# A change to a kernel

A Trainium2 kernel in Tile for eight cores. Each change is traced through the code before it is run; then its result is given, and at the end why.

## The inputs

From the reference program:

~~~python
kernel_name = 'mk_prb_d1_jaxref_r8_0d6f52'
_drawn_inputs = setup_float32
def setup_float32(seed: int=0):
    np.random.seed(seed)
    _w = jnp.asarray
    def _L0_attn_setup():
        import jax, jax.numpy as jnp
        import numpy as np
        DIM_IN, DIM_K, DIM_V, N_QUERY = (128, 128, 128, 8)
        def _kaiming_uniform(key, shape):
            fan_in = shape[-2] if len(shape) > 1 else shape[-1]
            gain = 1.0 / np.sqrt(3.0)
            bound = gain * np.sqrt(3.0 / fan_in)
            return jax.random.uniform(key, shape, jnp.float32, -bound, bound)
        key = jax.random.key(0)
        kx, kq, kk, kv, ko = jax.random.split(key, 5)
        x = jax.random.normal(kx, (4, 256, DIM_IN), dtype=jnp.float32)
        proj_q = _kaiming_uniform(kq, (N_QUERY, DIM_IN, DIM_K))
        proj_k = _kaiming_uniform(kk, (DIM_IN, DIM_K))
        proj_v = _kaiming_uniform(kv, (DIM_IN, DIM_V))
        proj_o = _kaiming_uniform(ko, (N_QUERY, DIM_IN, DIM_V))
        return {'x': x, 'proj_q': proj_q, 'proj_k': proj_k, 'proj_v': proj_v, 'proj_o': proj_o}
    _L0_attn_in = _L0_attn_setup()
    def _L0_ffn_setup():
        import jax, jax.numpy as jnp
        import numpy as np
        A, M, H = (4, 128, 128)
        E, N = (8, 512)
        key = jax.random.key(0)
        kx, k1, k2 = jax.random.split(key, 3)
        x = jax.random.normal(kx, (A, M, H), dtype=jnp.float32)
        w1 = jax.random.normal(k1, (E, H, N), dtype=jnp.float32) * 0.02
        w2 = jax.random.normal(k2, (E, N, H), dtype=jnp.float32) * 0.02
        return {'x': x, 'w1': w1, 'w2': w2}
    _L0_ffn_in = _L0_ffn_setup()
    _d = {'L0_attn_x': _L0_attn_in['x'], 'L0_attn_proj_q': _L0_attn_in['proj_q'], 'L0_attn_proj_k': _L0_attn_in['proj_k'], 'L0_attn_proj_v': _L0_attn_in['proj_v'], 'L0_attn_proj_o': _L0_attn_in['proj_o'], 'L0_ffn_w1': _L0_ffn_in['w1'], 'L0_ffn_w2': _L0_ffn_in['w2']}
    _x0 = _d['L0_attn_x']
    _d['L0_attn_x'] = jax.random.normal(jax.random.fold_in(jax.random.key(0), 1), (8, 1024, 128), dtype=_x0.dtype)
    del _x0
    return _d
def setup_float32(seed=0):
    import zlib
    import numpy as np
    out = dict(_drawn_inputs(seed))
    spreads = {}
    factors = {}
    for name, (base, spread) in spreads.items():
        noise = np.random.default_rng([zlib.crc32(name.encode()), seed]).standard_normal(out[name].shape)
        drawn = base * np.exp(spread * noise) if base else spread * noise
        out[name] = jnp.asarray(drawn.astype(out[name].dtype))
    for name, factor in factors.items():
        out[name] = (out[name] * factor).astype(out[name].dtype)
    return out
def setup_inputs():
    return {k: jnp.asarray(v).astype(jnp.bfloat16) for k, v in setup_float32(0).items()}
~~~

## The kernel

This version passes the check below.

~~~python
from contextlib import ExitStack
import concourse.bass as bass
from concourse import mybir
from concourse.libnrt import PhysicalAddress, get_dma_mask_from_physical, logical_to_physical_core_id
from concourse.masks import make_identity
BF = mybir.dt.bfloat16
F32 = mybir.dt.float32
ACT = mybir.ActivationFunctionType
ALU = mybir.AluOpType
ET = mybir.EngineType
CORES = ("core_a", "core_b", "hbm")
NH = 8
NB = 8
CB = 2
NC = 5
CQ = CB * 128
SHIFT = 50.0
LIMIT = 110.0 ** 2
AX = mybir.AxisListType.X
GROUP = [list(range(8))]
def input_shard_spec():
    return {
        "L0_attn_x": (CORES, None, None),
        "L0_ffn_w1": (CORES, None, None),
        "L0_ffn_w2": (CORES, None, None),
    }
def kernel(tc, ins, outs):
    nc = tc.nc
    x = ins["L0_attn_x"][0].rearrange("(p j) d -> p j d", j=NB)
    wq, wk = ins["L0_attn_proj_q"], ins["L0_attn_proj_k"]
    wv, wo = ins["L0_attn_proj_v"], ins["L0_attn_proj_o"]
    w1, w2 = ins["L0_ffn_w1"][0], ins["L0_ffn_w2"][0]
    out = outs[0][:, :, :].rearrange("r (p j) d -> p r (j d)", j=NB)
    x_last = ins["L0_attn_x"][0].rearrange("(h i j) d -> i h j d", h=2, j=NB)
    out_last = outs[0][:, :, :].rearrange("r (h i j) d -> i r h (j d)", h=2, j=NB)
    with ExitStack() as ctx:
        const = ctx.enter_context(tc.sbuf_pool(name="const", bufs=1))
        ptp = ctx.enter_context(tc.sbuf_pool(name="ptp", bufs=4))
        small = ctx.enter_context(tc.sbuf_pool(name="small", bufs=4))
        ring = ctx.enter_context(tc.psum_pool(name="ring", bufs=1))
        def ctile(shape, dt, name):
            return const.tile(shape, dt, name=name)
        xt = ctile([128, NB, 128], BF, "xt")
        wk_t = ctile([128, 128], BF, "wk_t")
        wv_t = ctile([128, 128], BF, "wv_t")
        wo_t = ctile([128, 4, 2, 128], BF, "wo_t")
        wq_t = ctile([128, NH, 128], BF, "wq_t")
        w1_t = ctile([128, 512], BF, "w1_t")
        w2_t = ctile([128, 4, 128], BF, "w2_t")
        wor = wo[:, :, :].rearrange("(a two) d v -> a (two d) v", two=2).rearrange("a (p e) v -> p a e v", e=2)
        wqr = wq[:, :, :].rearrange("h d k -> d h k")
        nc.sync.dma_start(out=xt[:, 0:4], in_=x[:, 0:4])
        nc.scalar.dma_start(out=xt[:, 4:6], in_=x[:, 4:6])
        for e in range(2):
            nc.gpsimd.dma_start(out=xt[64 * e:64 * e + 64, 6:8], in_=x_last[:, :, 6 + e])
        nc.sync.dma_start(out=wo_t[:], in_=wor)
        nc.scalar.dma_start(out=wv_t[:], in_=wv[:, :])
        nc.scalar.preload_act_table_set("natural_log_exp_and_others")
        nc.sync.dma_start(out=wk_t[:], in_=wk[:, :])
        nc.sync.dma_start(out=wq_t[:, 0:4], in_=wqr[:, 0:4])
        nc.sync.dma_start(out=wq_t[:, 4:8], in_=wqr[:, 4:8])
        nc.sync.dma_start(out=w1_t[:], in_=w1[:, :])
        nc.sync.dma_start(out=w2_t[:], in_=w2[:, :].rearrange("(c n) h -> n c h", n=128))
        warm = ctile([128, 512], BF, "warm")
        nc.vector.memset(warm[:], 0.0)
        eps_t = ctile([128, 1], F32, "eps_t")
        nc.vector.memset(eps_t[:], 1e-5)
        ident = ctile([128, 128], BF, "ident")
        make_identity(nc, ident[:])
        va = ctile([128, NB, NH, 130], BF, "va")
        nc.gpsimd.memset(va[:, :, :, 128:129], 1.0)
        ones = ctile([128, 1], BF, "ones")
        nc.vector.memset(ones[:], 1.0)
        mean_w = ctile([128, 1], BF, "mean_w")
        nc.vector.memset(mean_w[:], 1.0 / 512)
        xn = ctile([128, NB, 128], BF, "xn")
        xnT = ctile([128, NB, 128], BF, "xnT")
        xnTf = xnT[:].rearrange("p j t -> p (j t)")
        kT = ctile([128, NB, 128], BF, "kT")
        qT = ctile([128, NH, 1024], BF, "qT")
        sq = ctile([128, NH, 1024], BF, "sq")
        sqk = ctile([128, 1024], BF, "sqk")
        safe = ctile([128, 4], F32, "safe")
        good = ctile([128, 1], mybir.dt.int32, "good")
        xbar = ctile([128, 1], BF, "xbar")
        nkbar = ctile([128, 1], F32, "nkbar")
        yacc = ctile([128, NB, 128], F32, "yacc")
        yout = ctile([128, NB, 128], BF, "yout")
        every = ctile([128, 3, 8, CQ], BF, "every")
        every_last = ctile([64, 2, 8, CQ], BF, "every_last")
        woT = ctile([128, 1152], BF, "woT")
        bw = ctile([128, NH, 128], BF, "bw")
        ge = ctile([128, 128], BF, "ge")
        gall = ctile([128, 8, 128], BF, "gall")
        g_t = ctile([128, 128], BF, "g_t")
        def slot(dt=F32):
            turn[0] += 1
            tag = f"slot{turn[0] % 3}"
            return ring.tile([128, 1024], dt, name=tag, tag=tag)
        def acc_slot(dt=F32):
            turn[1] += 1
            tag = f"acc{turn[1] % 2}"
            return ring.tile([128, 512 if dt == F32 else 1024], dt, name=tag, tag=tag)
        turn = [0, 0]
        def flat(ap):
            return ap.rearrange("p a b -> p (a b)")
        cc = ctx.enter_context(tc.collective(replica_groups=GROUP, shared_outs=[gall[:], every[:], every_last[:]], sems=1 + NC))
        ctx.enter_context(tc.manual_schedule(engines={ET.PE, ET.Activation, ET.DVE, ET.SP}))
        st = ctile([128, NB, 6], F32, "st")
        mv = ctile([128, NB, 2], F32, "mv")
        lnv = ctile([128, NB], F32, "lnv")
        rstd = ctile([128, NB], F32, "rstd")
        def stats(js):
            for j in js:
                nc.vector.bn_stats(st[:, j], xt[:, j])
        def aggr(js):
            for j in js:
                nc.vector.bn_aggr(mv[:, j], st[:, j])
            sl = slice(js[0], js[-1] + 1)
            nc.scalar.activation(lnv[:, sl], mv[:, sl, 1], ACT.Ln, bias=eps_t[:])
            nc.scalar.activation(rstd[:, sl], lnv[:, sl], ACT.Exp, scale=-0.5)
        def apply(js):
            for j in js:
                nc.vector.tensor_scalar(xn[:, j], xt[:, j], mv[:, j, 0:1], rstd[:, j:j + 1],
                                        ALU.subtract, ALU.mult)
        def transposes(u):
            xps[u] = slot(BF)
            for i in range(4):
                nc.tensor.transpose(xps[u][:, i * 128:(i + 1) * 128], xn[:, 4 * u + i], ident[:])
        def evac_transposes(u):
            nc.vector.tensor_copy(xnTf[:, u * 512:(u + 1) * 512], xps[u][:, 0:512])
        xps = {}
        def evac_to(eng, dst, src):
            if eng == "a":
                nc.scalar.copy(dst, src)
            else:
                nc.vector.tensor_copy(dst, src)
        def wo_transposes(u):
            ps = acc_slot(BF) if u else slot(BF)
            if u == 0:
                nc.tensor.transpose(ps[:, 0:128], wv_t[:], ident[:])
            for i in range(4):
                nc.tensor.transpose(ps[:, 128 + i * 128:256 + i * 128], wo_t[:, 2 * u + i // 2, i % 2], ident[:])
            if u == 0:
                nc.scalar.copy(woT[:, 0:640], ps[:, 0:640])
            else:
                nc.vector.tensor_copy(woT[:, 640:1152], ps[:, 128:640])
        def bw_half(u):
            ps = acc_slot() if u else slot()
            rhs = woT[:, 128 + u * 512:640 + u * 512].rearrange("v (a e p) -> v a p e", a=2, e=2)
            nc.tensor.matmul(ps[:, 0:512], woT[:, 0:128], rhs, start=True, stop=True)
            evac_to("v" if u else "a", flat(bw[:, 4 * u:4 * u + 4]), ps[:, 0:512])
        ps = slot()
        for i in range(7):
            nc.tensor.matmul(ps[:, 0:512], warm[:, 0:128], warm[:], start=True, stop=True)
        stats(range(0, 4))
        aggr(range(0, 4))
        stats(range(4, 8))
        wo_transposes(0)
        apply(range(0, 4))
        transposes(0)
        aggr(range(4, 8))
        bw_half(0)
        evac_transposes(0)
        kps = acc_slot()
        for j in range(4):
            nc.tensor.matmul(kps[:, 0:1], xn[:, j], mean_w[:], start=(j == 0), stop=(j == 3))
        nc.vector.tensor_copy(xbar[:], kps[:, 0:1])
        nc.tensor.matmul(kps[:, 1:2], wk_t[:], xbar[:], start=True, stop=True)
        nc.vector.tensor_scalar(nkbar[:], kps[:, 1:2], -1.0, None, ALU.mult)
        items = []
        def keys(u):
            ps = acc_slot()
            nc.tensor.matmul(ps[:], wk_t[:], xnTf[:, u * 512:(u + 1) * 512], start=True, stop=True)
            nc.scalar.activation(flat(kT[:, 4 * u:4 * u + 4]), ps[:], ACT.Identity, bias=nkbar[:])
        def square(eng, dst, src):
            eng.tensor_tensor(dst, src, src, ALU.mult)
        def q_item(c, u, eng, sq_eng=None):
            def fill(ps):
                for i in range(4):
                    nc.tensor.matmul(ps[:, i * CQ:(i + 1) * CQ], wq_t[:, 4 * u + i], xnTf[:, c * CQ:(c + 1) * CQ],
                                     start=True, stop=True)
            def evac(ps):
                q = qT[:, 4 * u:4 * u + 4, c * CQ:(c + 1) * CQ]
                evac_to(eng, q, ps[:].rearrange("p (h q) -> p h q", h=4))
                if sq_eng:
                    square(sq_eng, sq[:, 4 * u:4 * u + 4, c * CQ:(c + 1) * CQ], q)
            items.append((fill, evac, None))
        def v_item(g, t, eng):
            def fill(ps):
                for i in range(4):
                    nc.tensor.matmul(ps[:, i * 256:(i + 1) * 256], xnT[:, 4 * t + i], flat(bw[:, 2 * g:2 * g + 2]),
                                     start=True, stop=True)
            def evac(ps):
                evac_to(eng, va[:, 4 * t:4 * t + 4, 2 * g:2 * g + 2, 0:128],
                        ps[:].rearrange("p (j h d) -> p j h d", j=4, h=2))
            items.append((fill, evac, None))
        def run(item):
            ps = slot()
            item[0](ps)
            item[1](ps)
        nm = ctile([128, 5], BF, "nm")
        nmax = ctile([128, 5], F32, "nmax")
        def norms(ps, col, blocks, at=0, start=True):
            n = len(blocks)
            for i, b in enumerate(blocks):
                nc.tensor.matmul(ps[:, at + i:at + i + 1], b, ones[:], start=start, stop=True, skip_group_check=not start)
            nc.vector.reduce_max(nm[:, col:col + 1], ps[:, at:at + n], axis=AX)
        def decide(ps, cols, at=0, start=True):
            n = len(cols)
            for i, c in enumerate(cols):
                nc.tensor.matmul(ps[:, at + i * 128:at + 128 + i * 128], nm[:, c:c + 1].to_broadcast([128, 128]),
                                 ident[:], start=start, stop=True, skip_group_check=not start)
            nc.vector.reduce_max(nmax[:, cols[0]:cols[-1] + 1],
                                 ps[:, at:at + n * 128].rearrange("p (k t) -> p k t", k=n), axis=AX)
            k = cols[-1] - 1
            nc.vector.tensor_scalar(safe[:, k:k + 1], nmax[:, k + 1:k + 2], nmax[:, 0:1], LIMIT, ALU.mult, ALU.is_le)
        def q_squares(h0, h1, c):
            return [sq[:, h, q * 128:(q + 1) * 128] for h in range(h0, h1) for q in range(c * CB, (c + 1) * CB)]
        SPARE = CB * 129
        hooks = {}
        def bound_hooks(k, blocks, at, then):
            hooks[at] = lambda acc: norms(acc, k + 1, blocks, SPARE, False)
            hooks[then] = lambda acc: decide(acc, [k + 1], SPARE, False)
        accs = {}
        def blocks_of(c):
            return [2 * c, 2 * c + 1] if c < 3 else [c + 3]
        def s_item(h, c, s, pieces=1):
            state = {}
            blocks = blocks_of(c)
            w = 128 * len(blocks)
            kbs = range(s * 4, s * 4 + 4) if c < 3 else range(NB)
            def fill(ps):
                for i, kb in enumerate(kbs):
                    nc.tensor.matmul(ps[:, i * w:(i + 1) * w], kT[:, kb], qT[:, h, blocks[0] * 128:blocks[0] * 128 + w],
                                     start=True, stop=True)
            def evac(ps):
                state["pt"] = pt = ptp.tile([128, 1024], BF, name="pt", tag="pt")
                k = 2 if c else h // 4
                n = 1024 // pieces
                for i in range(pieces):
                    nc.scalar.activation(pt[:, i * n:(i + 1) * n], ps[:, i * n:(i + 1) * n], ACT.Exp, bias=-SHIFT,
                                         scale=1.0 if c > 1 else safe[:, k:k + 1])
            def post():
                pt = state["pt"]
                if kbs[0] == 0:
                    accs[h, c] = acc_slot()
                acc = accs[h, c]
                for i, kb in enumerate(kbs):
                    for qb in range(len(blocks)):
                        nc.tensor.matmul(acc[:, qb * 129:(qb + 1) * 129], pt[:, i * w + qb * 128:i * w + (qb + 1) * 128],
                                         va[:, kb, h, 0:129], start=(kb == 0 and qb == 0),
                                         stop=(kb == NB - 1 and qb == len(blocks) - 1), skip_group_check=True)
                if (h, c, s) in hooks:
                    hooks[h, c, s](acc)
                if kbs[-1] == NB - 1:
                    finish(h, c)
            items.append((fill, evac, post))
        def ffn_fill(ps):
            for j in range(NB):
                nc.tensor.matmul(ps[:, j * 128:(j + 1) * 128], xnT[:, j], g_t[:], start=True, stop=True)
        def ffn_item():
            def evac(ps):
                nc.vector.tensor_tensor(flat(yacc[:, 0:CB]), ps[:, 0:CQ], flat(yacc[:, 0:CB]), ALU.add)
                nc.vector.tensor_tensor(flat(yacc[:, CB:NB]), ps[:, CQ:1024], flat(xt[:, CB:NB]), ALU.add)
            items.append((ffn_fill, evac, None))
        def slow_path():
            kept = list(turn)
            turn[0] += 1
            turn[1] += 1
            ps = slot()
            ffn_fill(ps)
            nc.vector.tensor_tensor(flat(yacc[:]), ps[:], flat(xt[:]), ALU.add)
            m = ctile([128, 1], F32, "slow_m")
            r = ctile([128, 1], F32, "slow_r")
            pb = ctile([128, NB, 128], BF, "slow_p")
            pT = ctile([128, NB, 128], BF, "slow_pT")
            vh = ctile([128, NB, 130], BF, "slow_v")
            qh = ctile([128, 1024], BF, "slow_q")
            qb = ctile([128, 128], BF, "slow_qb")
            with tc.For_i(0, NH) as h:
                nc.vector.tensor_copy(vh[:, :, 0:129], va[:, :, bass.ds(h, 1), 0:129].rearrange("p k o d -> p k (o d)"))
                nc.vector.tensor_copy(qh[:], qT[:, bass.ds(h, 1), :].rearrange("p o q -> p (o q)"))
                with tc.For_i(0, NB) as b:
                    nc.vector.tensor_copy(qb[:], qh[:, bass.ds(b * 128, 128)])
                    turn[0] = kept[0] + 1
                    ps = slot()
                    for u in range(2):
                        nc.tensor.matmul(ps[:, u * 512:(u + 1) * 512], qb[:], flat(kT[:, 4 * u:4 * u + 4]),
                                         start=True, stop=True)
                    nc.vector.reduce_max(m[:], ps[:], axis=AX, negate=True)
                    nc.scalar.activation(flat(pb[:]), ps[:], ACT.Exp, bias=m[:])
                    pp = slot(BF)
                    for kb in range(NB):
                        nc.tensor.transpose(pp[:, kb * 128:(kb + 1) * 128], pb[:, kb], ident[:])
                    nc.vector.tensor_copy(flat(pT[:]), pp[:])
                    acc = acc_slot()
                    for kb in range(NB):
                        nc.tensor.matmul(acc[:, 0:129], pT[:, kb], vh[:, kb, 0:129],
                                         start=(kb == 0), stop=(kb == NB - 1))
                    nc.vector.reciprocal(r[:], acc[:, 128:129])
                    y = yacc[:, bass.ds(b, 1)].rearrange("p o d -> p (o d)")
                    nc.vector.scalar_tensor_tensor(y, acc[:, 0:128], r[:], y, ALU.mult, ALU.add)
            nc.vector.tensor_copy(yout[:, 0:CB], yacc[:, 0:CB])
            turn[:] = kept
            nc.gpsimd.memset(kT[:], 0.0)
            nc.gpsimd.memset(va[:, :, :, 0:128], 0.0)
        def finish(h, c):
            acc = accs.pop((h, c))
            blocks = blocks_of(c)
            n = len(blocks)
            rl = small.tile([128, CB], F32, name="rl", tag="rl")
            a = acc[:, 0:n * 129].rearrange("p (j d) -> p j d", j=n)
            nc.vector.reciprocal(rl[:, 0:n], a[:, :, 128])
            for i, b in enumerate(blocks):
                prev = xt[:, b] if c == 0 and h == 0 else yacc[:, b]
                nc.vector.scalar_tensor_tensor(yout[:, b] if h == NH - 1 else yacc[:, b],
                                               a[:, i, 0:128], rl[:, i:i + 1], prev, ALU.mult, ALU.add)
            if h == NH - 1 and c > 0:
                if c == 1:
                    gather(0)
                gather(c)
        def ffn_weights():
            w1T = ctile([128, 4, 128], BF, "w1T")
            ps = slot(BF)
            for c in range(4):
                nc.tensor.transpose(ps[:, c * 128:(c + 1) * 128], w1_t[:, c * 128:(c + 1) * 128], ident[:])
            nc.vector.tensor_copy(flat(w1T[:]), ps[:, 0:512])
            def second():
                ps = slot()
                for c in range(4):
                    nc.tensor.matmul(ps[:, 0:128], w1T[:, c], w2_t[:, c], start=(c == 0), stop=(c == 3))
                nc.vector.tensor_copy(ge[:], ps[:, 0:128])
                inc = cc.remote_dma_broadcast_einops(gall[:], ge[:], remote_sem=cc.sems[0], repeat="R p f -> S p R f")
                cc.wait_inc(cc.sems[0], inc, acquire=[gall[:]])
            def third():
                gs = ctile([128, 4, 128], F32, "gs")
                nc.vector.tensor_tensor(gs[:], gall[:, 0:4], gall[:, 4:8], ALU.add)
                nc.vector.tensor_tensor(gs[:, 0:2], gs[:, 0:2], gs[:, 2:4], ALU.add)
                nc.vector.tensor_tensor(g_t[:], gs[:, 0], gs[:, 1], ALU.add)
            second.third = third
            return second
        def gather(c):
            cols = slice(c * CQ, (c + 1) * CQ)
            if c < 3:
                own = [(flat(yout[:, c * CB:(c + 1) * CB]), out[:, 0, cols], lambda r: every[:, c, r])]
                got, rest = every[:, c], out[:, 1:8, cols]
            else:
                last = slice(6 * 128, 8 * 128)
                got, rest = every_last[:, c - 3], out_last[:, 1:8, c - 3, last]
                own = []
                for e in range(2):
                    at = slice((6 + e) * 128, (7 + e) * 128)
                    own.append((yout[64 * e:64 * e + 64, c + 3], out_last[:, 0, c - 3, at],
                                lambda r, e=e: every_last[:, c - 3, r, e * 128:(e + 1) * 128]))
            for mine, place, _ in own:
                nc.sync.dma_start(out=place, in_=mine)
            for arm in tc.SwitchCoreId([ET.Pool, ET.SP], n=256):
                rank = arm.logical % 8
                phys = [logical_to_physical_core_id(arm.logical - rank + r, arm.node_id_4) for r in range(8)]
                root = [p for p in range(128) if physical(p, arm.node_id_4) == arm.logical - rank][0]
                masks = {}
                for r in range(1, 8):
                    p = [p for p in range(128) if physical(p, arm.node_id_4) == arm.logical - rank + r][0]
                    masks[r] = get_dma_mask_from_physical(p, root)
                if rank == 0:
                    total = sum(bin(m).count("1") for m in masks.values()) * len(own)
                    cc.wait_inc(cc.sems[1 + c], total, acquire=[got])
                    nc.sync.dma_start(out=rest, in_=got[:, 1:8])
                else:
                    pa = PhysicalAddress.from_phys(root, node_id=arm.node_id_4)
                    for mine, _, place in own:
                        cc.remote_dma(place(rank), mine, remote_sem=cc.sems[1 + c],
                                      pid=pa.pnc, routing_id=pa.rid, dma_engine_mask=masks[rank])
        def physical(p, node):
            from concourse.libnrt import physical_to_logical_core_id
            return physical_to_logical_core_id(p, node)
        apply(range(4, 8))
        keys(0)
        q_item(0, 0, "a")
        run(items.pop())
        v_item(0, 0, "a")
        first_v = items.pop()
        vps = slot()
        first_v[0](vps)
        transposes(1)
        evac_transposes(1)
        square(nc.vector, sqk[:, 0:512], flat(kT[:, 0:4]))
        keys(1)
        square(nc.vector, sq[:, 0:4, 0:CQ], qT[:, 0:4, 0:CQ])
        square(nc.vector, sqk[:, 512:1024], flat(kT[:, 4:8]))
        v_item(0, 1, "a")
        second_v = items.pop()
        vps2 = slot()
        second_v[0](vps2)
        bps = acc_slot()
        norms(bps, 1, q_squares(0, 4, 0))
        wo_transposes(1)
        norms(bps, 0, [sqk[:, i * 128:(i + 1) * 128] for i in range(8)], 64)
        decide(bps, [0, 1], 128)
        first_v[1](vps)
        second_v[1](vps2)
        s_item(0, 0, 0)
        s_item(0, 0, 1)
        s_item(1, 0, 0)
        q_item(0, 1, "a", nc.gpsimd)
        s_item(1, 0, 1)
        v_item(1, 0, "v")
        s_item(2, 0, 0)
        v_item(1, 1, "v")
        s_item(2, 0, 1)
        bound_hooks(1, q_squares(4, 8, 0), (2, 0, 0), (3, 0, 0))
        s_item(3, 0, 0)
        v_item(2, 0, "v")
        s_item(3, 0, 1)
        v_item(2, 1, "a")
        s_item(4, 0, 0)
        q_item(1, 0, "v", nc.gpsimd)
        s_item(4, 0, 1)
        q_item(1, 1, "a", nc.gpsimd)
        s_item(5, 0, 0)
        v_item(3, 0, "a")
        s_item(5, 0, 1)
        v_item(3, 1, "v")
        s_item(6, 0, 0)
        s_item(6, 0, 1)
        bound_hooks(2, q_squares(0, 8, 1), (6, 0, 0), (7, 0, 0))
        s_item(7, 0, 0)
        ffn_item()
        s_item(7, 0, 1)
        for h in range(NH):
            s_item(h, 1, 0)
            if h < 4:
                q_item(2 + h // 2, h % 2, "v", nc.gpsimd)
            s_item(h, 1, 1)
        bound_hooks(3, q_squares(0, 8, 2) + q_squares(0, 8, 3), (4, 1, 0), (5, 1, 0))
        more = hooks[5, 1, 0]
        def last_decision(acc):
            more(acc)
            nc.vector.tensor_reduce(safe[:, 3:4], safe[:], axis=AX, op=ALU.min)
            nc.vector.tensor_copy(good[:], safe[:, 3:4])
        hooks[5, 1, 0] = last_decision
        check_at = len(items) - 1
        for h in range(NH):
            s_item(h, 2, 0)
            s_item(h, 2, 1)
        for c in (3, 4):
            for h in range(NH):
                s_item(h, c, 0, 2 if c == 4 and h == NH - 1 else 1)
        D = 2
        n = len(items)
        for i in range(n + D):
            if i < n:
                fill, evac, _ = items[i]
                ps = slot()
                fill(ps)
                evac(ps)
            if i >= D and items[i - D][2]:
                items[i - D][2]()
            if i == check_at:
                ok = nc.values_load(good[0:1, 0:1], min_val=0, max_val=1)
                with tc.If(ok == 0, preferred_fallthrough_block=False):
                    slow_path()
            if i == 1:
                bw_half(1)
            if i == 8:
                second = ffn_weights()
            if i == 10:
                second()
            if i == 17:
                second.third()
~~~

## The check

Each version is built for the chip and then run in the instruction-level simulator with its race detector on. The run must end, and the outputs must be finite and agree with the reference within bounds. A version can fail by a data race, a semaphore race, a deadlock, NaN or inf, wrong values, a read of memory that it has not written, or a refusal by the build. The simulator fills memory that was never written with NaN and refuses most reads of bytes that still belong to an earlier tile. Tile gives a tile its slot at its first write; tiles of one tag take their slots in the order in which the code first writes them, while other ready work may be reordered; a deadlock over slots is found when the kernel is built.

## Change 1, to the kernel above

~~~diff
--- before.py
+++ after.py
@@ -41,6 +41,7 @@
         def ctile(shape, dt, name):
             return const.tile(shape, dt, name=name)
         xt = ctile([128, NB, 128], BF, "xt")
+        xr = ctile([128, 2, 128], BF, "xr")
         wk_t = ctile([128, 128], BF, "wk_t")
         wv_t = ctile([128, 128], BF, "wv_t")
         wo_t = ctile([128, 4, 2, 128], BF, "wo_t")
@@ -50,15 +51,15 @@
         wor = wo[:, :, :].rearrange("(a two) d v -> a (two d) v", two=2).rearrange("a (p e) v -> p a e v", e=2)
         wqr = wq[:, :, :].rearrange("h d k -> d h k")
         nc.sync.dma_start(out=xt[:, 0:4], in_=x[:, 0:4])
-        nc.scalar.dma_start(out=xt[:, 4:6], in_=x[:, 4:6])
-        for e in range(2):
-            nc.gpsimd.dma_start(out=xt[64 * e:64 * e + 64, 6:8], in_=x_last[:, :, 6 + e])
+        nc.scalar.dma_start(out=xt[:, 4:8], in_=x[:, 4:8])
         nc.sync.dma_start(out=wo_t[:], in_=wor)
         nc.scalar.dma_start(out=wv_t[:], in_=wv[:, :])
         nc.scalar.preload_act_table_set("natural_log_exp_and_others")
         nc.sync.dma_start(out=wk_t[:], in_=wk[:, :])
         nc.sync.dma_start(out=wq_t[:, 0:4], in_=wqr[:, 0:4])
         nc.sync.dma_start(out=wq_t[:, 4:8], in_=wqr[:, 4:8])
+        for e in range(2):
+            nc.gpsimd.dma_start(out=xr[64 * e:64 * e + 64], in_=x_last[:, :, 6 + e])
         nc.sync.dma_start(out=w1_t[:], in_=w1[:, :])
         nc.sync.dma_start(out=w2_t[:], in_=w2[:, :].rearrange("(c n) h -> n c h", n=128))
         warm = ctile([128, 512], BF, "warm")
@@ -178,7 +179,9 @@
         def q_item(c, u, eng, sq_eng=None):
             def fill(ps):
                 for i in range(4):
-                    nc.tensor.matmul(ps[:, i * CQ:(i + 1) * CQ], wq_t[:, 4 * u + i], xnTf[:, c * CQ:(c + 1) * CQ],
+                    nc.tensor.matmul(ps[:, i * CQ:(i + 1) * CQ], wq_t[:, 4 * u + i],
+                                     xnTf[:, c * CQ:(c + 1) * CQ] if c < 3 else
+                                     xnT[:, 6:8].rearrange("p e (h i) -> p h e i", h=2),
                                      start=True, stop=True)
             def evac(ps):
                 q = qT[:, 4 * u:4 * u + 4, c * CQ:(c + 1) * CQ]
@@ -258,11 +261,14 @@
             items.append((fill, evac, post))
         def ffn_fill(ps):
             for j in range(NB):
-                nc.tensor.matmul(ps[:, j * 128:(j + 1) * 128], xnT[:, j], g_t[:], start=True, stop=True)
+                h = (j - 6) * 64
+                nc.tensor.matmul(ps[:, j * 128:(j + 1) * 128], xnT[:, j] if j < 6 else xnT[:, 6:8, h:h + 64], g_t[:],
+                                 start=True, stop=True)
         def ffn_item():
             def evac(ps):
                 nc.vector.tensor_tensor(flat(yacc[:, 0:CB]), ps[:, 0:CQ], flat(yacc[:, 0:CB]), ALU.add)
-                nc.vector.tensor_tensor(flat(yacc[:, CB:NB]), ps[:, CQ:1024], flat(xt[:, CB:NB]), ALU.add)
+                nc.vector.tensor_tensor(flat(yacc[:, CB:6]), ps[:, CQ:768], flat(xt[:, CB:6]), ALU.add)
+                nc.vector.tensor_tensor(flat(yacc[:, 6:8]), ps[:, 768:1024], flat(xr[:]), ALU.add)
             items.append((ffn_fill, evac, None))
         def slow_path():
             kept = list(turn)
@@ -270,7 +276,8 @@
             turn[1] += 1
             ps = slot()
             ffn_fill(ps)
-            nc.vector.tensor_tensor(flat(yacc[:]), ps[:], flat(xt[:]), ALU.add)
+            nc.vector.tensor_tensor(flat(yacc[:, 0:6]), ps[:, 0:768], flat(xt[:, 0:6]), ALU.add)
+            nc.vector.tensor_tensor(flat(yacc[:, 6:8]), ps[:, 768:1024], flat(xr[:]), ALU.add)
             m = ctile([128, 1], F32, "slow_m")
             r = ctile([128, 1], F32, "slow_r")
             pb = ctile([128, NB, 128], BF, "slow_p")
~~~

### Trace

1. The hunks in order:
   - `xr = ctile([128, 2, 128], BF, "xr")`: a new const tile, 512 B per partition.
   - Loads: the scalar queue now loads `xt[:, 4:8]` from `x[:, 4:8]`. The two gpsimd loads from `x_last` move later and target `xr[64*e:64*e+64]`.
   - `q_item`: for c = 3 the moving operand becomes a view of `xnT[:, 6:8]`. Other c are unchanged.
   - `ffn_fill`: for j = 6, 7 the stationary operand becomes `xnT[:, 6:8, h:h + 64]`.
   - `ffn_item`: the residual add is split at block 6, with `xr` for blocks 6 and 7.
   - `slow_path`: the same split, with `xt[:, 0:6]` and `xr`.
   - No semaphore, existing pool tag or PSUM slot count changes.

2. Token order before the change. `x_last` is `"(h i j) d -> i h j d"` with h=2, j=8, so i has 64 values and the token is 512h + 8i + j. The old load put token 512h + 8i + 6 + e into `xt[64e+i, 6+h]`. Blocks 6 and 7 therefore held rows split by halves, as `out_last` at the output needs: `yout[64 * e:64 * e + 64, c + 3]` goes to `out_last[:, 0, c - 3, at]`, where `at` is column block 6+e. For c = 3 that is h = 0, and for c = 4 it is h = 1.

3. Token order after the change. `xt[p, 6+e]` holds token 8p + 6 + e. With p = 64h + i this is 512h + 8i + 6 + e. The same tokens are present with (h, e) exchanged between block and partition half. Keys must agree with values, and queries, FFN and residual with the output, so each consumer of blocks 6 and 7 is taken below.

4. Loads. `x[:, 4:8]` is [128, 4, 128] and the destination has the same shape. Each gpsimd DMA has source `x_last[:, :, 6 + e]` of [64, 2, 128] and destination `xr[64e:64e+64]` of [64, 2, 128]. It leaves token 512h + 8i + 6 + e at `xr[64e+i, h]`, the old content of `xt[:, 6:8]`. Partitions 0-63 and 64-127 are both written, with both h, so no byte of `xr` remains unwritten. Partition steps occur only in dim 0.

5. Is the first read of `xr` ordered after those two DMAs? The first reader is the vector add in `ffn_item`, and Tile records the write-then-read dependency on the same tile name. The list `manual_schedule(engines={ET.PE, ET.Activation, ET.DVE, ET.SP})` comes after the loads, and the old gpsimd loads into `xt` were also read by vector instructions after it. The ordering rests on the tile's semaphores rather than queue position, so moving the DMA later only delays it. It lies ahead of the gpsimd memset and the collective work, and nothing it needs lies behind it. No cycle arises.

6. Statistics and normalisation. `nc.vector.bn_stats(st[:, j], xt[:, j])` for j = 4..7 works per partition row, so each token keeps its own mean and rstd at its new place. `xn[:, 6+e]` and, after `transposes(1)`, `xnT[:, 6+e, t]` with t = 64h + i carry token 512h + 8i + 6 + e. `xbar` sums blocks 0 to 3 only and is untouched.

7. Keys and values. `keys(1)` reads `xnTf[:, 512:1024]`, and `v_item(g, 1, ...)` uses `xnT[:, 4 + i]` as stationary. Thus `kT[:, kb, t]` and `va[t, kb]` are both in the new order for kb = 6, 7. In `post`, `pt` has key t on partition t, from stationary `kT[:, kb]`, and it multiplies `va[:, kb, h, 0:129]`. Key and value rows agree, and the softmax sum does not depend on key order. `sqk` is squared from the same `kT` and only its maximum is used.

8. Queries. For c = 3 the moving operand is `xnT[:, 6:8].rearrange("p e (h i) -> p h e i", h=2)`, with shape [128, 2, 2, 64] and steps 64, 128, 1. Output column n = 128h + 64e + i. At n = 0: e=0, t=0, token 6. At n = 64: e=1, t=0, token 7. At n = 128: e=0, t=64, token 518. At n = 255: e=1, t=127, token 1023. The old columns 768 + n had exactly these tokens. So `qT[:, :, 768:1024]` keeps the half-split order that blocks 6 and 7 of `yacc` need. The calls `q_item(2 + h // 2, h % 2, ...)` reach c = 3 with h = 2, 3; c = 0, 1, 2 stop at column 767.

9. Is that moving operand legal? It has 256 columns for an output of 256 fp32 columns, half a bank, at i*CQ = 0, 256, 512, 768, so no output crosses a bank. It has three free dims, which fits the operand's 4-D pattern described by the Trainium skill ("SBUF — State Buffer"). `bw_half` likewise feeds a four-index view into a flat output. Partitions come from dim 0 with a step of one row.

10. FFN stationary. j = 6 gives h = 0 and `xnT[:, 6:8, 0:64]`; j = 7 gives h = 64 and `xnT[:, 6:8, 64:128]`. Column m = 64e + i becomes output partition 64e + i, with token 512(j-6) + 8i + 6 + e. That is block j in the half-split order, the same as q and `xr`. For j < 6 the negative h is never used, because the conditional selects `xnT[:, j]`.

11. Is a two-dim stationary legal? It has 2 x 64 = 128 columns on 128 partitions, filling the 128x128 array, with steps 128 and 1 inside the tensor's own row. The same page of the skill describes a matrix operand as a start address plus step/count pairs, and it lists the stationary operand among reads measured with a later step. The fast-weight-load page bounds the column step at 1024 elements, and here the steps are 1 and 128. It does not say how a two-dim weight is cut into chunks. The cut into four 32-column chunks falls cleanly inside the 64-column runs, so no chunk straddles the jump. No printed line rejects it; a small doubt about the builder's shape check remains.

12. `ffn_item` evacuation. `ps[:, CQ:768]` is 512 columns against `yacc[:, 2:6]` and `xt[:, 2:6]`, 4 x 128 each. `ps[:, 768:1024]` is 256 columns against `yacc[:, 6:8]` and `xr`. With the first add over 0:256 all 1024 columns are covered once. Each instruction has one PSUM and one SBUF input, both starting at partition 0. The adds write disjoint ranges, so neighbours on VectorE have no new dependency. Blocks 6 and 7 then take `prev = yacc[:, b]` in `finish`, since c is 3 or 4 there, so the raw `xt[:, 6:8]` is never used as a residual.

13. `slow_path`. `ps[:, 0:768]` pairs with `xt[:, 0:6]` and `ps[:, 768:1024]` with `xr`. Its attention reads `qT` by block b, in the half-split order, and `kT`/`va` in the common key order, then adds to `yacc[:, b]`. Orders agree. Taken or not, `xr` has already been loaded by two unconditional DMAs.

14. Remaining reads of blocks 6 and 7: `q_squares(0, 8, 3)` reads `sq`, in the same layout as `qT`, for a maximum. `gather(3)` and `gather(4)` read `yout` in the half-split order and are unchanged, as are their wait totals. Space grows by 512 B, with the large tiles totalling near 110 KiB, far from the limit.

15. Weighing: the permutation is undone at both query-side readers and in the residual, while keys and values are permuted together. The riskiest new access is the stationary `xnT[:, 6:8, h:h + 64]`; its column 64e + i matches `xr[64e+i, h]`, written by `x_last[:, :, 6 + e]`. No race, slot or value fault was found, and only the builder's acceptance of the split stationary operand leaves a small doubt. The forecast is a pass.

Verdict before the run: it passes the check (chance of passing: 90 in 100).

### Result

The version was refused by the build.

~~~text
AssertionError: matmul: the stationary operand (lhsT) lowers to [[1024, 128], [128, 2], [1, 64]], which must be a [K, M] pattern with exactly one free dimension (got 3 dims including the partition dim); slice or rearrange lhsT so its free dims merge (the compiler back end: "RHS AP can only have one free dimension")
~~~

## Trying a fix

The builder allows the stationary operand one free dimension. In `ffn_fill` the change passes `xnT[:, 6:8, h:h + 64]` for j = 6 and 7. A row of `xnT` has 8 x 128 = 1024 elements, hence [1024, 128]; the two blocks lie 128 apart, [128, 2]; each gives a run of 64, [1, 64]. The step of 128 exceeds the run of 64, so the dims cannot merge. A repair can supply 128 adjacent columns in the order 64e + i, matching `xr`. Copying both blocks into a small tile in that order does this and leaves the loads, keys, values and queries of the change alone. Every other printed stationary operand is one contiguous run or a broadcast column; the regrouped view in `q_item` is a moving operand, which `bw_half` also has.

~~~diff
--- before.py
+++ after.py
@@ -78,4 +78,5 @@
         xnT = ctile([128, NB, 128], BF, "xnT")
         xnTf = xnT[:].rearrange("p j t -> p (j t)")
+        xf = ctile([128, 2, 128], BF, "xf")
         kT = ctile([128, NB, 128], BF, "kT")
         qT = ctile([128, NH, 1024], BF, "qT")
@@ -262,6 +263,5 @@
         def ffn_fill(ps):
             for j in range(NB):
-                h = (j - 6) * 64
-                nc.tensor.matmul(ps[:, j * 128:(j + 1) * 128], xnT[:, j] if j < 6 else xnT[:, 6:8, h:h + 64], g_t[:],
+                nc.tensor.matmul(ps[:, j * 128:(j + 1) * 128], xnT[:, j] if j < 6 else xf[:, j - 6], g_t[:],
                                  start=True, stop=True)
         def ffn_item():
@@ -393,4 +393,6 @@
         transposes(1)
         evac_transposes(1)
+        nc.gpsimd.tensor_copy(xf[:].rearrange("p h (e i) -> p h e i", e=2),
+                              xnT[:, 6:8].rearrange("p e (h i) -> p h e i", h=2))
         square(nc.vector, sqk[:, 0:512], flat(kT[:, 0:4]))
         keys(1)
~~~

`xf[:, j - 6]` is one run of 128 columns, and its column 64e + i is the one that the refused slice named. The copy is unconditional, precedes both callers of `ffn_fill`, and Tile orders it after `evac_transposes(1)` and before the matmuls. It writes all of `xf`, which adds 512 bytes per partition. The remaining risk is a fault that the refusal hid, chiefly the builder's view of the moving operand in `q_item`; `bw_half` makes that small. Chance of passing: 91 in 100.

The patched version passed the check.

The run confirms that `xf[:, j - 6]` is accepted and that values and ordering hold in the simulator; the patched version was not run on a chip. The patch cures the fault for the check by supplying another operand. It gives up 512 bytes per partition and one Pool copy, and keeps all that the change set out to do. Writing blocks 6 and 7 in split order in `evac_transposes` is another possible place, untested; the plain slices of `xnT` would then have to return in both `q_item` and `ffn_fill`.

## Why change 1 failed

The rule is stated in the builder's message, which quotes the compiler back end for it: a stationary operand is a [K, M] pattern, and its free dims have to merge into one. The "RHS" in the quoted line is this operand, not the `rhs` of the kernel's code. It applies to lhsT; the passing run kept the moving view in `q_item`, so that view was never at fault. Before the change `ffn_fill` passed `xnT[:, j]` for every j, which met the rule.

On a chip. The build refuses this version, so no program exists and nothing reaches a chip.

The trace in hindsight. Step 11 went wrong. It asked "Is a two-dim stationary legal?" and concluded "No printed line rejects it", leaving only a small doubt about the builder's shape check. It relied on the SBUF page listing a stationary read with a later step. That page speaks of how the chip addresses partitions; the builder accepts less. The contrast was in the code: `xnT[:, j]`, `wq_t[:, 4 * u + i]` and `kT[:, kb]` each have one free dim, and the multi-dim `rhs` in `bw_half` is a moving operand, as step 9 used it. The four chunks of 32 columns gave step 11 a reason on which legality did not turn.

Step 15 named the right access as riskiest but defended it by column arithmetic, which says nothing about the form of the operand. The orders in steps 8 and 10 hold, and the patched version keeps both: the query view unchanged, and column 64e + i through `xf`.

To carry over. When a change slices a matmul's stationary operand across two axes, check that its free dims merge into a single step and count; a multi-dim view used as the moving operand elsewhere does not vouch for the stationary side.
